# A change to a kernel

A Trainium2 kernel in raw Bass for eight cores. Each change is traced through the code before it is run; then its result is given, and at the end why.

## The inputs

From the reference program:

~~~python
kernel_name = 'mk_sandwich_d1_jaxref_1024_27425e'
def setup_inputs(seed: int = 0):
    np.random.seed(seed)
    _w = jnp.asarray
    def _L0_attn_setup():
        import jax, jax.numpy as jnp
        import numpy as np
        NUM_HEADS = 16
        WINDOW = 256
        def _sliding_window_attn(x, wq, wk, wv, wo):
            B, S, D = x.shape
            H, W = (NUM_HEADS, WINDOW)
            Dh = D // H
            nb = S // W
            def proj(w):
                y = (x @ w.T).reshape(B, nb, W, H, Dh)
                return y.transpose(0, 3, 1, 2, 4)
            q = proj(wq)
            k = proj(wk)
            v = proj(wv)
            zpad = jnp.zeros((B, H, 1, W, Dh), dtype=x.dtype)
            kpad = jnp.concatenate([zpad, k], axis=2)
            vpad = jnp.concatenate([zpad, v], axis=2)
            k2 = jnp.concatenate([kpad[:, :, :-1], kpad[:, :, 1:]], axis=3)
            v2 = jnp.concatenate([vpad[:, :, :-1], vpad[:, :, 1:]], axis=3)
            scores = jnp.einsum('bhjqd,bhjkd->bhjqk', q, k2) / jnp.sqrt(jnp.asarray(Dh, dtype=x.dtype))
            qi = jnp.arange(W)[:, None]
            ki = jnp.arange(2 * W)[None, :]
            band = (ki >= qi + 1) & (ki <= qi + W)
            kpos_ok = (jnp.arange(nb)[:, None, None] - 1) * W + ki[None] >= 0
            mask = band[None] & kpos_ok
            neg = jnp.finfo(scores.dtype).min
            scores = jnp.where(mask[None, None], scores, neg)
            attn = jax.nn.softmax(scores, axis=-1)
            out = jnp.einsum('bhjqk,bhjkd->bhjqd', attn, v2)
            out = out.transpose(0, 2, 3, 1, 4).reshape(B, S, D)
            return out @ wo.T
        key = jax.random.key(seed)
        k1, k2, k3, k4, k5 = jax.random.split(key, 5)
        B, S, D = (2, 4096, 1024)
        scale = 0.02
        return {'x': jax.random.normal(k1, (B, S, D), dtype=jnp.float32), 'wq': jax.random.normal(k2, (D, D), dtype=jnp.float32) * scale, 'wk': jax.random.normal(k3, (D, D), dtype=jnp.float32) * scale, 'wv': jax.random.normal(k4, (D, D), dtype=jnp.float32) * scale, 'wo': jax.random.normal(k5, (D, D), dtype=jnp.float32) * scale}
    _L0_attn_in = _L0_attn_setup()
    def _L0_ffn_setup():
        import jax, jax.numpy as jnp
        import numpy as np
        INPUT_SIZE = 1024
        OUTPUT_SIZE = 1024
        key = jax.random.key(seed)
        kx, kt, kp, ktn, kpn = jax.random.split(key, 5)
        x = jax.random.normal(kx, (8, 2048, INPUT_SIZE), dtype=jnp.float32)
        theta = jax.random.normal(kt, (INPUT_SIZE, OUTPUT_SIZE), dtype=jnp.float32) * 0.02
        phi = jax.random.normal(kp, (INPUT_SIZE, OUTPUT_SIZE), dtype=jnp.float32) * 0.02
        theta_noise = jax.random.normal(ktn, (INPUT_SIZE, OUTPUT_SIZE), dtype=jnp.float32) * 0.01
        phi_noise = jax.random.normal(kpn, (INPUT_SIZE, OUTPUT_SIZE), dtype=jnp.float32) * 0.01
        return {'x': x, 'theta': theta, 'phi': phi, 'theta_noise': theta_noise, 'phi_noise': phi_noise}
    _L0_ffn_in = _L0_ffn_setup()
    _d = {
        "L0_attn_x": _L0_attn_in["x"],
        "L0_attn_wq": _L0_attn_in["wq"],
        "L0_attn_wk": _L0_attn_in["wk"],
        "L0_attn_wv": _L0_attn_in["wv"],
        "L0_attn_wo": _L0_attn_in["wo"],
        "L0_ffn_theta": _L0_ffn_in["theta"],
        "L0_ffn_phi": _L0_ffn_in["phi"],
        "L0_ffn_theta_noise": _L0_ffn_in["theta_noise"],
        "L0_ffn_phi_noise": _L0_ffn_in["phi_noise"],
    }
    _x0 = _d["L0_attn_x"]
    _d["L0_attn_x"] = jax.random.normal(jax.random.fold_in(jax.random.key(seed), 1), (16, 2048, 1024), dtype=_x0.dtype)
    del _x0
    return _d
~~~

## The kernel

This version passes the check below. Parts that the changes do not touch are left out, as marked.

~~~python
import contextlib
import numpy as np
import ml_dtypes
import concourse.bass as bass
import concourse.mybir as mybir
from concourse.bass_utils import run_bass_kernel_spmd
F32 = mybir.dt.float32
BF16 = mybir.dt.bfloat16
AF = mybir.ActivationFunctionType
ALU = mybir.AluOpType
AX = mybir.AxisListType
D = 1024
DH = 64
W = 256
KC = 8
HP = 8
EPS = 1e-5
NEG = -1.0e30
HALF_PI_REST = float(np.float64(np.pi / 2) - np.float64(np.float32(np.pi / 2)))
class Ctr:
    def __init__(self, sem):
        self.sem = sem
        self.v = 0
class Prog:
    def __init__(self, ctr):
        self.ops = []
        self.ctr = ctr
        self.seen = {}
    def wait(self, *toks):
        for tok in toks:
            if tok is None:
                continue
            ctr, val = tok
            if self.seen.get(ctr, 0) < val:
                self.seen[ctr] = val
                self.ops.append((None, ctr.sem, val))
    def do(self, fn):
        self.ops.append((fn, None, 0))
    def inc(self, fn):
        self.ctr.v += 1
        self.ops.append((fn, self.ctr.sem, 1))
        return (self.ctr, self.ctr.v)
    def dma(self, ctr, out, in_):
        ctr.v += 16
        self.ops.append((lambda e: e.dma_start(out=out, in_=in_), ctr.sem, 16))
        return (ctr, ctr.v)
    def turn(self, ctr, out, in_):
        ctr.v += 16
        self.ops.append((lambda e: e.dma_start_transpose(out=out, in_=in_), ctr.sem, 16))
        return (ctr, ctr.v)
    def emit(self, eng):
        for fn, sem, n in self.ops:
            if fn is None:
                eng.wait_ge(sem, n)
            elif sem is None:
                fn(eng)
            else:
                fn(eng).then_inc(sem, n)
def build_nc(seqs=2, nblk=8):
    NB = seqs * nblk
    T = NB * W
    nc = bass.Bass("TRN2", target_bir_lowering=False, dynamic_dma_scratch_size=1024)
    x_d = nc.dram_tensor("x", [T, D], F32, kind="ExternalInput").ap()
    y_d = nc.dram_tensor("y", [T, D], F32, kind="ExternalOutput").ap()
    w_d = [nc.dram_tensor(n, [D, D], F32, kind="ExternalInput").ap()
           for n in ["wkT", "wqT", "wvT", "woT"]]
    tr_d = [[nc.dram_tensor(n, [D, D], F32, kind="ExternalInput").ap() for n in p]
            for p in [["tha", "thb"], ["pha", "phb"]]]
    mask_d = nc.dram_tensor("mask", [128, 256], F32, kind="ExternalInput").ap()
    eye_d = nc.dram_tensor("eye", [128, 128], F32, kind="ExternalInput").ap()
    cst_d = nc.dram_tensor("cst", [128, 8], F32, kind="ExternalInput").ap()
    x2_d = nc.dram_tensor("x2", [T, D], F32).ap()
    trig_d = nc.dram_tensor("trig", [2, 2, 128, KC * D], BF16).ap()
    sums_d = nc.dram_tensor("sums", [2, 2, 128, 8192], BF16).ap()
    with contextlib.ExitStack() as ctx:
        E = ctx.enter_context
        wreg = [E(nc.sbuf_tensor(f"wreg{i}", [128, 16384], BF16)) for i in range(4)]
        x_sb = E(nc.sbuf_tensor("x_sb", [128, 2048], F32))
        xth = E(nc.sbuf_tensor("xth", [128, 2048], BF16))
        xtl = E(nc.sbuf_tensor("xtl", [128, 2048], BF16))
        q_sb = E(nc.sbuf_tensor("q_sb", [128, 2048], F32))
        k_sb = E(nc.sbuf_tensor("k_sb", [128, 4096], F32))
        v_sb = E(nc.sbuf_tensor("v_sb", [128, 4096], F32))
        p_sb = E(nc.sbuf_tensor("p_sb", [128, 1536], F32))
        pt_sb = E(nc.sbuf_tensor("pt_sb", [128, 1536], F32))
        aoh = E(nc.sbuf_tensor("aoh", [128, 2048], BF16))
        aol = E(nc.sbuf_tensor("aol", [128, 2048], BF16))
        o_sb = E(nc.sbuf_tensor("o_sb", [128, 1024], F32))
        r_sb = E(nc.sbuf_tensor("r_sb", [128, 2048], F32))
        xnh = E(nc.sbuf_tensor("xnh", [128, 2048], BF16))
        mask = E(nc.sbuf_tensor("mask_s", [128, 256], F32))
        eye = E(nc.sbuf_tensor("eye_s", [128, 128], F32))
        cst = E(nc.sbuf_tensor("cst_s", [128, 8], F32))
        stats = E(nc.sbuf_tensor("stats", [128, 224], F32))
        bank = [E(nc.psum_tensor(f"pb{i}", [128, 512], F32)) for i in range(8)]
        DB, SB, TB, AB = (0, 1), (2, 3, 4), (5, 6), 7
        def new(name):
            return Ctr(E(nc.semaphore(name)))
        pe, dv, ac, po, sp = (Prog(new(n)) for n in ["s_pe", "s_dv", "s_ac", "s_po", "s_sp"])
# ... lines 100 to 110 left out
        c_y = [new(f"d_y{i}") for i in range(2)]
        c_ws = [new(f"d_ws{i}") for i in range(2)]
        c_xw = [new(f"d_xw{i}") for i in range(4)]
        tok = {}
        bfree = {b: () for b in range(8)}
        turn = {"d": 0, "s": 0, "banks": DB, "staged": True}
        def wh(r, kc, c0, n):
            return wreg[r][:, kc * 1024 + c0:kc * 1024 + c0 + n]
        def wl(r, kc, c0, n):
            return wreg[r][:, 8192 + kc * 1024 + c0:8192 + kc * 1024 + c0 + n]
        def dense_bank():
            b = turn["banks"][turn["d"] % len(turn["banks"])]
            turn["d"] += 1
            return b
        def load_x(src, blk, waits=()):
            sp.wait(*waits)
            for tt in range(2):
                r0 = blk * W + tt * 128
                tok["x", tt] = sp.dma(c_x[tt], x_sb[:, tt * 1024:(tt + 1) * 1024], src[r0:r0 + 128, :])
# ... lines 130 to 135 left out
        def ln_stats(src, base, i, waits):
            dv.wait(*waits)
            for h in range(2):
                o = base + i * 12 + h * 6
                t = dv.inc(lambda e, o=o, h=h: e.bn_stats(
                    stats[:, o:o + 6], src[:, h * 512:(h + 1) * 512]))
            return t
        def ln_rstd(base, n, t):
# ... lines 144 to 150 left out
            t = dv.inc(lambda e: e.tensor_scalar_add(
                stats[:, base + 28:base + 28 + n], mean[:, :, 1:2].rearrange("p n o -> p (n o)"), EPS))
            po.wait(t, t_const)
            return po.inc(lambda e: e.tensor_tensor(
                stats[:, base + 30:base + 30 + n], stats[:, base + 28:base + 28 + n], cst[:, 2:2 + n], ALU.pow))
        def ln_apply(dst, src, base, i, t):
            dv.wait(t)
            return dv.inc(lambda e: e.tensor_scalar(
                dst, src, stats[:, base + 24 + 2 * i:base + 25 + 2 * i],
                stats[:, base + 30 + i:base + 31 + i], op0=ALU.subtract, op1=ALU.mult))
        LN_X, LN_O, LN_M = 24, 64, (104, 144)
        def ln_x(split=True):
            halves = [x_sb[:, 0:1024], x_sb[:, 1024:2048]]
            st = {}
            def stat(i):
                st["t"] = ln_stats(halves[i], LN_X, i, [tok["x", i]])
            def rstd():
                st["t"] = ln_rstd(LN_X, 2, st["t"])
            def app(i):
                tok["xn", i] = (ln_apply(halves[i], halves[i], LN_X, i, st["t"]),)
            def high(i):
                hi = xnh[:, i * 1024:(i + 1) * 1024]
                ac.wait(*tok["xn", i], tok.get("xt_done"))
                tok["xn", i] = (ac.inc(lambda e: e.activation(hi, halves[i], AF.Copy)),)
            def low(i):
                hi = xnh[:, i * 1024:(i + 1) * 1024]
                lo = x_sb[:].bitcast(BF16)[:, i * 2048:i * 2048 + 1024]
                th = tok["xn", i][0]
                dv.wait(th)
                tl = dv.inc(lambda e: e.scalar_tensor_tensor(
                    lo, halves[i], 1.0, hi, op0=ALU.mult, op1=ALU.subtract))
                tok["xn", i] = (th, tl)
# ... lines 183 to 188 left out
        def xt_fill(f, waits):
            dsth, dstl = xts[0]
            b = TB[f % 2]
            pe.wait(*tok["xn", 0], *tok["xn", 1], t_const, *bfree[b])
            t = None
            for i in range(4):
# ... lines 195 to 208 left out
        def norm_first():
            base = (LN_X, LN_O)
            halves = [x_sb[:, 0:1024], x_sb[:, 1024:2048]]
            r0 = ln_rstd(base[0], 1, ln_stats(halves[0], base[0], 0, [tok["x", 0]]))
            t1 = ln_stats(halves[1], base[1], 0, [tok["x", 1]])
            tok["xn", 0] = (ln_apply(halves[0], halves[0], base[0], 0, r0),)
            r1 = ln_rstd(base[1], 1, t1)
            tok["xn", 1] = (ln_apply(halves[1], halves[1], base[1], 0, r1),)
        def xt_first():
# ... lines 218 to 235 left out
            tok["xt_pe"] = done[3]
        def xt_rows(par, waits):
            xlo = x_sb[:].bitcast(BF16)
            sp.wait(*waits, *tok["xn", 0], *tok["xn", 1])
            for tt in range(2):
                for dst, src in zip(xts[par], (xnh[:, tt * 1024:(tt + 1) * 1024],
                                               xlo[:, tt * 2048:tt * 2048 + 1024])):
                    out = dst.rearrange("p (k t) -> p k t", t=256)[:, :, tt * 128:(tt + 1) * 128]
                    t = sp.turn(c_xt[par], out, src)
            for f in range(4):
                tok["xt", par, f] = (t,)
            tok["xt_done"] = t
        def three(hi_a, lo_a, hi_b, lo_b):
            return [(hi_a, hi_b), (hi_a, lo_b), (lo_a, hi_b)]
        def kq_steps(g, m, which):
            st = {}
            def step(half):
                if half == 0:
                    st["b"] = dense_bank()
                    pe.wait(*tok["w", which], *bfree[st["b"]])
                b = st["b"]
                t = None
# ... lines 258 to 272 left out
        def kq_out(g, m, which, b, t):
            ac.wait(t, tok.get(("s", g - 1, m)))
            if which == 0:
                o = m * 512 + (g % 2) * 256
                dst = k_sb[:, o:o + 256]
                sc = 1.0
            else:
                dst = q_sb[:, m * 256:(m + 1) * 256]
                sc = 0.125
            te = ac.inc(lambda e: e.activation(dst, bank[b][:, 0:256], AF.Copy, scale=sc))
            bfree[b] = (te,)
            tok["kq", which, g, m] = te
        def v_steps(g, nh):
            st = {}
            def step(k2):
                if k2 == 0:
                    st["b"] = (dense_bank(), dense_bank())
                    pe.wait(*tok["w", 2], *bfree[st["b"][0]], *bfree[st["b"][1]])
                pe.wait(*tok["xt", 0, k2])
                last = [None, None]
# ... lines 293 to 306 left out
                if k2 == 3:
                    for tt in range(2):
                        b = st["b"][tt]
                        dst = v_sb[:, (g % 2) * 2048 + tt * 1024 + nh * 512:
                                   (g % 2) * 2048 + tt * 1024 + (nh + 1) * 512]
                        dv.wait(last[tt], tok.get(("av", g - 1, 4 * nh + 3)), tok.get("wo_hi"))
                        te = dv.inc(lambda e, b=b, dst=dst: e.tensor_copy(dst, bank[b][:]))
                        bfree[b] = (te,)
                        tok["v", g, nh] = te
            return [lambda k2=k2: step(k2) for k2 in range(4)]
        def o_steps(g, tt, nh):
            st = {}
            def step(third):
                if third == 0:
                    st["b"] = dense_bank()
                    pe.wait(*tok["w", 3], *tok["ao", g], *bfree[st["b"]])
                b = st["b"]
                pairs = []
                for kc in range(KC):
                    ah = aoh[:, kc * 256 + tt * 128:kc * 256 + (tt + 1) * 128]
                    al = aol[:, kc * 256 + tt * 128:kc * 256 + (tt + 1) * 128]
                    pairs += three(ah, al, wh(3, kc, nh * 512, 512), wl(3, kc, nh * 512, 512))
                t = None
                for i in range(8 * third, 8 * third + 8):
                    a, r = pairs[i]
                    f = lambda e, a=a, r=r, i=i: e.matmul(bank[b][:], a, r, start=(i == 0), stop=(i == 23))
                    if i == 23:
                        t = pe.inc(f)
                    else:
                        pe.do(f)
                if third == 2:
                    tok["o_pe", g] = t
                    ac.wait(t, tok.get("o_free"))
                    te = ac.inc(lambda e: e.activation(o_sb[:, nh * 512:(nh + 1) * 512], bank[b][:], AF.Copy))
                    bfree[b] = (te,)
                    if nh == 1:
                        later.extend(ln_o(g, tt, te))
            return [lambda k=k: step(k) for k in range(3)]
        def ln_o(g, tt, te):
            st = {"t": te}
            def stat():
                t = ln_stats(o_sb[:], LN_O, 0, [te])
                st["t"] = ln_rstd(LN_O, 1, t)
            def app():
                tn = ln_apply(o_sb[:], o_sb[:], LN_O, 0, st["t"])
                r = r_sb[:, tt * 1024:(tt + 1) * 1024]
                po.wait(tn, tok["r"])
                ta = po.inc(lambda e: e.tensor_tensor(r, r, o_sb[:], ALU.add))
                tok["o_free"] = ta
                r0 = g * W + tt * 128
                sp.wait(ta)
                tok["x2"] = sp.dma(c_x2, x2_d[r0:r0 + 128, :], r)
            return [stat, app]
        def tiles(g, qs):
            return (range(2 - qs, 3) if g % nblk == 0 else range(3))
        def unit(e, qs):
            return (2 * e + qs) * 384
        def scores(g, hp, qs):
# ... lines 365 to 368 left out
            turn["s"] += 2
            pe.wait(tok["kq", 0, g, hp], tok["kq", 1, g, hp], *bfree[sbk[0]], *bfree[sbk[1]])
            pieces = []
            k0 = 256 - qs * 128
# ... lines 373 to 391 left out
            for e2 in range(2):
# ... lines 393 to 401 left out
                tm = dv.inc(lambda e, e2=e2, sc=sc: e.tensor_reduce(
                    stats[:, col + e2:col + e2 + 1], sc, axis=AX.X, op=ALU.max, negate=True))
                ac.wait(tm, tok.get(("t", qs)))
                texp = ac.inc(lambda e, e2=e2, pu=pu, sc=sc: e.activation(
                    pu, sc, AF.Exp, bias=stats[:, col + e2:col + e2 + 1], scale=1.0,
# ... lines 407 to 409 left out
            tr = dv.inc(lambda e: e.reciprocal(stats[:, col + 4:col + 6], stats[:, col + 2:col + 4]))
            po.wait(texp, tr)
            for e2 in range(2):
                pu = p_sb[:, unit(e2, qs) + c0:unit(e2, qs) + c1]
                tok["p", e2, qs] = po.inc(lambda e, e2=e2, pu=pu: e.tensor_scalar(
                    pu, pu, stats[:, col + 4 + e2:col + 5 + e2], 1.0, op0=ALU.mult, op1=ALU.mult))
        def transposes(g, hp, qs):
            ps = tiles(g, qs)
            c0 = ps[0] * 128
            for e2 in range(2):
                u = unit(e2, qs)
                b = TB[e2]
                pe.wait(tok["p", e2, qs], *bfree[b])
                t = None
                for p in ps:
# ... lines 425 to 428 left out
                if e2 == 0:
                    ac.wait(t, tok.get("av_last"))
                    te = ac.inc(lambda e, dst=dst, src=src: e.activation(dst, src, AF.Copy))
                else:
                    dv.wait(t, tok.get("av_last"))
                    te = dv.inc(lambda e, dst=dst, src=src: e.tensor_copy(dst, src))
                bfree[b] = (te,)
                tok["pt", e2, qs] = te
        def attend(g, hp):
            j0 = g % nblk == 0
            b, h0 = AB, (hp % 2) * 256
            pe.wait(*(tok["pt", e2, qs] for e2 in range(2) for qs in range(2)))
            pe.wait(tok["v", g, hp // 4], *bfree[b])
            pv, cv = ((g - 1) % 2) * 2048, (g % 2) * 2048
            t = None
# ... lines 444 to 467 left out
        def attend_out(g, dh, dl, av):
            t = tok["av_last"]
            ac.wait(t, tok.get(("o_pe", g - 1)))
            th = ac.inc(lambda e: e.activation(dh, av, AF.Copy))
            dv.wait(t, th, tok.get(("o_pe", g - 1)))
            tl = dv.inc(lambda e: e.scalar_tensor_tensor(
                dl, av, 1.0, dh, op0=ALU.mult, op1=ALU.subtract))
            bfree[AB] = (th, tl)
            tok["ao", g] = (th, tl)
        def weight_load(which, c, stage, ctr, waits=()):
            src = w_d[which][c * 256:(c + 1) * 256, :].rearrange("(a p) d -> p a d", p=128)
            sp.wait(*waits)
            tok["wl", which, c] = sp.dma(ctr, stage.rearrange("p (a d) -> p a d", d=D), src)
        def tile_load(which, kc, stage, ctr):
            src = w_d[which][kc * 128:(kc + 1) * 128, :]
            tok["wl", which, kc // 2] = tok["wlt", kc] = sp.dma(ctr, stage, src)
        def tile_hi(which, kc, stage, waits=()):
            dh = wreg[which][:, kc * 1024:(kc + 1) * 1024]
            ac.wait(*waits)
            th = ac.inc(lambda e: e.activation(dh, stage, AF.Copy))
            tok["wh", which, kc // 2] = tok["wth", which, kc] = th
        def tile_lo(which, kc, stage):
            dh = wreg[which][:, kc * 1024:(kc + 1) * 1024]
            dl = wreg[which][:, 8192 + kc * 1024:8192 + (kc + 1) * 1024]
            th = tok["wth", which, kc]
            dv.wait(th)
            tl = dv.inc(lambda e: e.scalar_tensor_tensor(
                dl, stage, 1.0, dh, op0=ALU.mult, op1=ALU.subtract))
            tok["wt2", which, kc] = tok["wc", which, kc // 2] = tok["w", which] = (th, tl)
        def weight_hi(which, c, stage, waits=()):
            dh = wreg[which][:, c * 2048:(c + 1) * 2048]
            ac.wait(tok["wl", which, c], *waits)
            tok["wh", which, c] = ac.inc(lambda e: e.activation(dh, stage, AF.Copy))
        def weight_lo(which, c, stage, waits=()):
            dh = wreg[which][:, c * 2048:(c + 1) * 2048]
            dl = wreg[which][:, 8192 + c * 2048:8192 + (c + 1) * 2048]
            th = tok["wh", which, c]
            dv.wait(tok["wl", which, c], th, *waits)
            tl = dv.inc(lambda e: e.scalar_tensor_tensor(
                dl, stage, 1.0, dh, op0=ALU.mult, op1=ALU.subtract))
            tok["wc", which, c] = tok["w", which] = (th, tl)
        def weight_pair(which, c, stage, waits=()):
            weight_hi(which, c, stage, waits)
            weight_lo(which, c, stage, waits)
        def first_kq(which):
            t = [None] * 8
            for kc in range(KC):
# ... lines 515 to 517 left out
                for lows in range(2):
                    pe.wait(*((tl,) if lows else (th, *tok["xt", 0, kc // 2])))
                    for m in range(8):
                        if kc == 0 and lows == 0:
                            pe.wait(*bfree[m])
                        terms = three(wh(which, kc, m * 128, 128), wl(which, kc, m * 128, 128), xh, xl)
                        for i in ((2,) if lows else (0, 1)):
# ... lines 525 to 534 left out
        def trig_chunk(i):
            which, kc, c0 = i // 8, i % 8 // 2, i % 2 * 256
            a, b = r_sb[:, 0:1024], r_sb[:, 1024:2048]
            return [lambda: trig_load(which, kc, c0, a, b), lambda: None, lambda: None,
                    lambda: trig_sum(which, a, b), lambda: trig_sin(which, a, b),
                    lambda: (trig_high(b), quarter_sums(a, b, 0)),
                    lambda: (trig_low(b), trig_store(which, kc, c0), quarter_sums(a, b, 1)),
                    lambda: quarter_sums(a, b, 2), lambda: None,
                    lambda: trig_high(a), lambda: (trig_low(a), sums_store(which, kc, c0))]
        def trig_load(which, kc, c0, a, b):
            sp.wait(tok.get("x2"), tok.get("trig_free"), tok.get("wo_stage"))
            for n, dst in enumerate((a, b)):
                for i in range(2):
                    r0 = (kc + 4 * i) * 128
                    src = tr_d[which][n][r0:r0 + 128, :].rearrange("p (j c) -> p j c", j=2)[:, :, c0:c0 + 256]
                    tok["trig_in"] = sp.dma(
                        c_tl, dst[:, i * 512:(i + 1) * 512].rearrange("p (j c) -> p j c", j=2), src)
        def trig_sum(which, a, b):
            dv.wait(tok["trig_in"])
            if which == 0:
                t = dv.inc(lambda e: e.scalar_tensor_tensor(a, a, HALF_PI_REST, b, op0=ALU.add, op1=ALU.add))
            else:
                t = dv.inc(lambda e: e.tensor_add(a, a, b))
            tok["trig_sum"] = t
        def trig_sin(which, a, b):
            ac.wait(tok["trig_sum"], t_const)
            if which == 0:
                t = ac.inc(lambda e: e.activation(b, a, AF.Sin, bias=cst[:, 0:1], scale=1.0))
            else:
                t = ac.inc(lambda e: e.activation(b, a, AF.Sin))
            tok["trig_sin"] = t
        def quarter_sums(a, b, n):
            q = lambda v, i, w=1: v[:, i * 256:(i + w) * 256]
            dv.wait(tok["trig_sin"], tok.get("quarters"))
            if n == 0:
                right = b.rearrange("p (i j c) -> p i j c", j=2, c=256)[:, :, 1:2, :]
# ... lines 571 to 578 left out
        def trig_high(v):
            ac.wait(tok["trig_sin"], tok.get("quarters"), tok.get("o_free"), tok.get("trig_st"))
            tok["trig_hi"] = ac.inc(lambda e: e.activation(obf[:, 0:1024], v, AF.Copy))
        def trig_low(v):
            th = tok["trig_hi"]
            dv.wait(th)
            tok["trig_lo"] = dv.inc(lambda e: e.scalar_tensor_tensor(
                obf[:, 1024:2048], v, 1.0, obf[:, 0:1024], op0=ALU.mult, op1=ALU.subtract))
        def trig_store(which, kc, c0):
            sp.wait(tok["trig_hi"], tok["trig_lo"])
            for n in range(2):
                for i in range(2):
                    o = (kc + 4 * i) * D
                    dst = trig_d[which, n, :, o:o + D].rearrange("p (j c) -> p j c", j=2)[:, :, c0:c0 + 256]
                    src = obf[:, n * 1024 + i * 512:n * 1024 + (i + 1) * 512].rearrange("p (j c) -> p j c", j=2)
                    tok["trig_st"] = sp.dma(c_ts, dst, src)
            tok["o_free"] = tok["trig_st"]
        def sums_store(which, kc, c0):
            tok["trig_free"] = tok["trig_lo"]
            sp.wait(tok["trig_hi"], tok["trig_lo"])
            for n in range(2):
                dst = sums_d[which, n].rearrange("p (q k) -> p q k", q=4)[:, :, kc * 512 + c0:kc * 512 + c0 + 256]
                src = obf[:, n * 1024:(n + 1) * 1024].rearrange("p (q c) -> p q c", q=4)
                tok["trig_st"] = sp.dma(c_ts, dst, src)
            tok["o_free"] = tok["trig_st"]
        def load_res(g):
            sp.wait(tok.get("x2"), tok.get("trig_free"), tok.get("wo_stage"))
            for tt in range(2):
                r0 = g * W + tt * 128
                tok["r"] = sp.dma(c_r, r_sb[:, tt * 1024:(tt + 1) * 1024], x_d[r0:r0 + 128, :])
        f32v = wreg[2][:].bitcast(F32)
        res = [f32v[:, 0:2048], f32v[:, 2048:4096]]
        sq, mg = f32v[:, 4096:6144], f32v[:, 6144:8192]
        def load_trig(waits):
            sp.wait(*waits)
            for r in range(2):
                for n in range(2):
                    tok["wt", r] = sp.dma(c_cs[r], wreg[r][:, n * 8192:(n + 1) * 8192], trig_d[r, n])
        def load_resid2(b):
            sp.wait(tok.get(("y", b % 2)))
            for tt in range(2):
                r0 = b * W + tt * 128
                tok["res", b % 2] = sp.dma(c_res[b % 2], res[b % 2][:, tt * 1024:(tt + 1) * 1024],
                                           x2_d[r0:r0 + 128, :])
        def f_steps(b, tt, nh, r):
            st = {}
            fh, fl = xts[b % 2]
            def step(third):
                if third == 0:
                    st["b"] = dense_bank()
                    pe.wait(tok["wt", r], *bfree[st["b"]])
                bk = st["b"]
                pairs = []
# ... lines 632 to 644 left out
                if third == 2:
                    o = tt * 1024 + nh * 512
                    dst = (sq if r == 0 else mg)[:, o:o + 512]
                    tok["f_pe", b % 2] = t
                    ac.wait(t, tok.get(("mg", tt, nh)))
                    te = ac.inc(lambda e: e.activation(dst, bank[bk][:], AF.Square))
                    bfree[bk] = (te,)
# ... lines 652 to 659 left out
        def ln_m(b, tt, nh, fin, m, sqh, te):
            st = {}
            def root():
                dv.wait(te)
                t = dv.inc(lambda e: e.tensor_add(m, m, sqh))
                ac.wait(t)
                st["t"] = ac.inc(lambda e: e.activation(m, m, AF.Sqrt))
            def stat():
                dv.wait(st["t"])
                o = LN_M[tt] + nh * 6
                st["t"] = dv.inc(lambda e: e.bn_stats(stats[:, o:o + 6], m))
                if fin:
                    st["t"] = ln_rstd(LN_M[tt], 1, st["t"])
            def app():
                row = tt * 1024
                dst = res[b % 2][:, row:row + 1024]
                both = mg[:, row:row + 1024]
                r0 = b * W + tt * 128
                for h in (1, 0):
                    mh, rh = both[:, h * 512:(h + 1) * 512], dst[:, h * 512:(h + 1) * 512]
                    tn = ln_apply(mh, mh, LN_M[tt], 0, st["t"])
                    q = (dv, po)[h]
                    q.wait(tn, tok["res", b % 2])
                    ta = q.inc(lambda e, rh=rh, mh=mh: e.tensor_tensor(rh, rh, mh, ALU.add))
                    tok["mg", tt, h] = ta
                for h in (0, 1):
                    sp.wait(tok["mg", tt, h])
                    tok["y", b % 2] = sp.dma(c_y[b % 2], y_d[r0:r0 + 128, h * 512:(h + 1) * 512],
                                             dst[:, h * 512:(h + 1) * 512])
            return [root, stat, app] if fin else [root, stat]
        def ffn(b):
            out = []
            for tt in range(2):
                for nh in range(2):
                    for r in range(2):
                        out += f_steps(b, tt, nh, r)
            return out
        pbf, ptbf, wbf = p_sb[:].bitcast(BF16), pt_sb[:].bitcast(BF16), wreg[3][:]
        qrt = [((pbf[:, 0:1536], pbf[:, 1536:3072]), (aoh[:], aol[:])),
               ((ptbf[:, 0:1536], ptbf[:, 1536:3072]), (xth[:], xtl[:]))]
        sums = [(wbf[:, 0:8192], wbf[:, 8192:16384]), (k_sb[:].bitcast(BF16), v_sb[:].bitcast(BF16))]
        hold = [q_sb[:, i * 512:(i + 1) * 512] for i in range(4)]
        T1, T3, T2, T4 = range(4)
        def load_sums(r, waits):
            sp.wait(*waits)
            for n in range(2):
                tok["ws", r] = sp.dma(c_ws[r], sums[r][n], sums_d[r, n])
        def rows_parts(b):
            halves = [x_sb[:, 0:1024], x_sb[:, 1024:2048]]
            a11, a12, a21, a22 = (x_sb[:, i * 512:(i + 1) * 512] for i in range(4))
            s1, s2, s3, s4 = (r_sb[:, i * 512:(i + 1) * 512] for i in range(4))
            alo, slo = x_sb[:].bitcast(BF16), r_sb[:].bitcast(BF16)
            (dah, dal), (dsh, dsl) = qrt[b % 2]
            st = {}
            def stat(i):
                st["t"] = ln_stats(halves[i], LN_X, i, [tok["x", i]])
            def rstd():
                st["r"] = ln_rstd(LN_X, 2, st["t"])
            def app(i):
                st["xn", i] = ln_apply(halves[i], halves[i], LN_X, i, st["r"])
            def diff(out, i0, i1, op, *waits):
                dv.wait(*waits)
                return dv.inc(lambda e: e.tensor_tensor(out, i0, i1, op))
            def sums12():
                t = diff(s1, a21, a22, ALU.add, st["xn", 1], *tok["s_rows"])
                st["s", 0] = diff(s2, s1, a11, ALU.subtract, t)
            def sums34():
                diff(s3, a11, a21, ALU.subtract, st["xn", 0])
                st["s", 1] = diff(s4, a12, s2, ALU.subtract, st["s", 0])
            def high(key, dst, src, *waits):
                ac.wait(*waits)
                st["h", key] = ac.inc(lambda e: e.activation(dst, src, AF.Copy))
            def low(key, dst, src, hi, *waits):
                dv.wait(st["h", key], *waits)
                st["l", key] = dv.inc(lambda e: e.scalar_tensor_tensor(
                    dst, src, 1.0, hi, op0=ALU.mult, op1=ALU.subtract))
            def high_a():
                high("a", xnh[:, 0:1024], halves[0], st["xn", 0], tok["a_rows"])
            def high_a2():
                high("a2", xnh[:, 1024:1536], a22, st["xn", 1])
            def high_s(q):
                c = slice(q * 1024, (q + 1) * 1024)
                high(("s", q), obf[:, c], r_sb[:, c], st["s", q], *tok["s_rows"])
            def low_a():
                low("a", alo[:, 0:1024], halves[0], xnh[:, 0:1024], st["s", 1])
            def low_a2():
                low("a2", alo[:, 1024:1536], a22, xnh[:, 1024:1536], st["l", "a"])
            def low_s(q):
                c = slice(q * 1024, (q + 1) * 1024)
                low(("s", q), slo[:, c], r_sb[:, c], obf[:, c], st["s", 1], *([st["l", ("s", 0)]] if q else []))
            def turn_a():
                sp.wait(tok["wino", b % 2], st["h", "a"], st["l", "a"], st["h", "a2"], st["l", "a2"])
                for n, (c, w) in enumerate(((0, 1024), (1024, 512))):
                    for dst, src in ((dah, xnh), (dal, alo)):
                        tok["aw", n] = sp.turn(
                            c_xw[n], dst[:, c:c + w].rearrange("p (k t) -> p k t", t=128), src[:, c:c + w])
                tok["a_rows"] = tok["aw", 1]
                st["a_in"] = [tok["aw", 0], tok["aw", 1]]
            def turn_s(q):
                c = slice(q * 1024, (q + 1) * 1024)
                sp.wait(st["h", ("s", q)], st["l", ("s", q)])
                for dst, src in ((dsh, obf), (dsl, slo)):
                    tok["sw", q] = sp.turn(
                        c_xw[2 + q], dst[:, c].rearrange("p (k t) -> p k t", t=128), src[:, c])
            def ends():
                tok["s_rows"] = (tok["sw", 0], tok["sw", 1])
                for p in range(3):
                    tok["wx", b % 2, "a", p] = tok["aw", p // 2]
                for p in range(4):
                    tok["wx", b % 2, "s", p] = tok["sw", p // 2]
                if b + 1 < NB:
                    load_x(x2_d, b + 1, st["a_in"])
            return [lambda: stat(0), lambda: stat(1), rstd, lambda: app(0),
                    lambda: (app(1), high_a()), lambda: (sums12(), high_a2()),
                    lambda: (sums34(), high_s(0)), lambda: (low_a(), high_s(1)),
                    lambda: (low_a2(), turn_a()), lambda: (low_s(0), turn_s(0)),
                    lambda: (low_s(1), turn_s(1), ends())]
        def wino(b):
            par = b % 2
            bk, st = {}, {}
            def product(r, name, xp, wp):
                first = (r, name) not in bk
                if first:
                    bk[r, name] = dense_bank()
                    pe.wait(*bfree[bk[r, name]])
                bank_ = bank[bk[r, name]]
                kind, p = xp
                xh, xl = qrt[par][kind == "s"]
                pe.wait(tok["wx", par, kind, p], tok["wt", r])
                if wp[0] == "t":
                    pe.wait(tok["ws", r])
                t = None
                for kc in range(4):
                    c = p * 512 + kc * 128
                    if wp[0] == "t":
                        o = wp[1] * 2048 + kc * 512
                        ws_h, ws_l = (v[:, o:o + 512] for v in sums[r])
                    else:
                        ws_h, ws_l = (f(r, kc + 4 * wp[1], wp[2] * 512, 512) for f in (wh, wl))
                    for i, (a, w) in enumerate(three(xh[:, c:c + 128], xl[:, c:c + 128], ws_h, ws_l)):
                        f = lambda e, a=a, w=w, s=(first and kc == 0 and i == 0), z=(kc == 3 and i == 2): \
                            e.matmul(bank_[:], a, w, start=s, stop=z, skip_group_check=not first)
                        if kc == 3 and i == 2:
                            t = pe.inc(f)
                        else:
                            pe.do(f)
                return t
            def keep(r, name, n, t):
                ac.wait(t, tok.get(("hold", n)))
                src, dst = bank[bk[r, name]], hold[n]
                te = ac.inc(lambda e: e.activation(dst, src[:], AF.Copy))
                st["keep", n] = te
                return te
            def part(r, tt, nh):
                o = tt * 1024 + nh * 512
                return (sq, mg)[r][:, o:o + 512]
            def square(r, tt, nh, src, t):
                dst = part(r, tt, nh)
                ac.wait(t, tok.get(("mg", tt, nh)))
                te = ac.inc(lambda e: e.activation(dst, src, AF.Square))
                if r == 1:
                    later.extend(ln_m(b, tt, nh, nh != tt, dst, part(0, tt, nh), te))
                return te
            def total(r, name, n, tt, nh, t):
                dst, src = part(r, tt, nh), bank[bk[r, name]]
                dv.wait(t, st["keep", n], tok.get(("mg", tt, nh)))
                te = dv.inc(lambda e: e.tensor_tensor(dst, src[:], hold[n], ALU.add))
                tok["hold", n] = te
                square(r, tt, nh, dst, te)
                return te
            def p1(r):
                t = product(r, "a", ("a", 0), ("b", 0, 0))
                st["p1", r] = keep(r, "a", r, t)
            def p2(r):
                t = product(r, "c", ("a", 1), ("b", 1, 0))
                bfree[bk[r, "c"]] = (total(r, "c", r, 0, 0, t),)
            def p6(r):
                pe.wait(st["p1", r])
                t = product(r, "a", ("s", 1), ("t", T2))
                st["u2", r] = keep(r, "a", 2 + r, t)
            def p7(r):
                t = product(r, "b", ("s", 2), ("t", T3))
                st["p7", r] = keep(r, "b", r, t)
            def p5(r):
                pe.wait(st["u2", r])
                t = product(r, "a", ("s", 0), ("t", T1))
                st["c22", r] = total(r, "a", r, 1, 1, t)
            def p4(r):
                pe.wait(st["p7", r])
                t = product(r, "b", ("a", 2), ("t", T4))
                bfree[bk[r, "b"]] = (total(r, "b", 2 + r, 1, 0, t),)
            def p3(r):
                pe.wait(st["c22", r])
                t = product(r, "a", ("s", 3), ("b", 1, 1))
                bfree[bk[r, "a"]] = (square(r, 0, 1, bank[bk[r, "a"]][:], t),)
                tok["wino", par] = t
            return [lambda f=f, r=r: f(r) for f in (p1, p2, p6, p7, p5, p4, p3) for r in range(2)]
        def next_rows(b):
            if b + 1 < NB:
                xt_rows((b + 1) % 2, [tok.get(("f_pe", (b + 1) % 2)), tok["s", NB - 1, 7]])
                if b + 2 < NB:
                    load_x(x2_d, b + 2, [tok["xt_done"], tok["x2"]])
                load_resid2(b + 1)
        def run(steps, n):
            for _ in range(min(n, len(steps))):
                steps.pop(0)()
        f32o, f32w = wreg[3][:].bitcast(F32), wreg[2][:].bitcast(F32)
        st_a = [(f32o[:, i * 2048:(i + 1) * 2048], c_w[i]) for i in range(4)]
        st_b = [(f32w[:, i * 2048:(i + 1) * 2048], c_wb[i]) for i in range(4)]
        tiles0 = [st_a[0][0][:, i * 1024:(i + 1) * 1024] for i in range(2)]
        for kc, ctr in ((0, c_w[0]), (1, c_w[5])):
            tile_load(0, kc, tiles0[kc], ctr)
        for c in range(1, 4):
            weight_load(0, c, *st_a[c])
        for c in range(4):
            weight_load(1, c, *st_b[c])
        norm_first()
        xt_first()
        for kc in range(2):
            tile_hi(0, kc, tiles0[kc], [tok["wlt", kc]])
            tile_lo(0, kc, tiles0[kc])
# ... lines 881 to 897 left out
        steps = v_steps(0, 0)
# ... lines 899 to 904 left out
        def wo_tile(kc, low):
            c, h = kc // 2, kc % 2
            stage = st_o[c % 2][0][:, h * 1024:(h + 1) * 1024]
            if low:
                tile_lo(3, kc, stage)
                tok["wo_hi"], tok["wo_stage"] = tok["w", 3]
            else:
                tile_hi(3, kc, stage, [tok["wl", 3, c], *(x for i in range(4) for x in tok["wc", 2, i])])
        def wo_parts(k0):
            return ([lambda: wo_tile(k0, False)]
                    + [lambda k=k: (wo_tile(k, True), wo_tile(k + 1, False)) for k in range(k0, k0 + 3)]
                    + [lambda: wo_tile(k0 + 3, True)])
# ... lines 917 to 920 left out
        for g in range(NB):
            last = g == NB - 1
            for s in range(HP):
# ... lines 924 to 942 left out
                def fill(f):
                    if s == 0 and g == 0 and NB > 1:
                        xt_fill(f, [tok.get(("v_pe", f))])
                def nxt(qs):
                    if s < 7:
                        scores(g, s + 1, qs)
                    elif not last:
                        scores(g + 1, 0, qs)
                def go(n):
                    if later:
                        later.pop(0)()
                    run(dense, n)
# ... lines 955 to 984 left out
                    elif NB > 1:
                        load_x(x2_d, 1, [*gone, tok["x2"]])
                if s == 2 and g > 0:
                    chunks = range((g - 1) * 16 // (NB - 2), min(g * 16 // (NB - 2), 16))
                    for i in chunks:
                        later += trig_chunk(i)
                    done = 5 if len(chunks) < 2 else 6
                if s == done:
                    while later:
                        later.pop(0)()
                    load_res(g)
                if s == (2 if last else done) and NB > 1:
                    later += ln_x()
                if s == 7 and g == NB - 2:
                    load_trig([tok["trig_st"], tok["kq", 0, g + 1, 7], tok["kq", 1, g + 1, 7]])
                if s == 1 and last:
                    sp.wait(tok["v", g, 1])
                    load_resid2(0)
                if s == 6 and last:
                    while later:
                        later.pop(0)()
                    next_rows(0)
        load_sums(1, [tok["av_last"]])
        steps = ffn(1)
        run(steps, 3)
        for n, f in enumerate(o_steps(NB - 1, 0, 0) + o_steps(NB - 1, 0, 1)
                              + o_steps(NB - 1, 1, 0) + o_steps(NB - 1, 1, 1)):
            f()
            if later:
                later.pop(0)()
        load_sums(0, [tok["o_pe", NB - 1]])
        while later:
            run(steps, 1)
            later.pop(0)()
        turn["banks"] = DB + SB[:2]
        tok["wino", 0] = tok["wino", 1] = tok["o_pe", NB - 1]
        tok["s_rows"], tok["a_rows"] = (tok["x2"], tok["o_free"]), tok["xt_done"]
        rows = rows_parts(2)
        run(steps, len(steps) - 17)
        while steps:
            run(steps, 1)
            run(rows, 1)
            if later:
                later.pop(0)()
        turn["banks"] = tuple(range(8))
        for b in range(2, NB):
            load_resid2(b)
            rows = rows_parts(b + 1) if b + 1 < NB else []
            for n, f in enumerate(wino(b)):
                f()
                if later:
# ... lines 1036 to 1038 left out
        while later:
            later.pop(0)()
        sp.wait(tok["y", 0], tok.get(("y", 1)))
        block = E(nc.Block())
        @block.sync
        def _(e):
            sp.emit(e)
        @block.tensor
        def _(e):
            pe.emit(e)
        @block.vector
        def _(e):
            dv.emit(e)
        @block.scalar
        def _(e):
            ac.emit(e)
        @block.gpsimd
        def _(e):
            po.emit(e)
    return nc
def _host_consts():
    qi = np.arange(128)[:, None]
    ki = np.arange(128)[None, :]
    mask = np.zeros((128, 256), dtype=np.float32)
    mask[:, 0:128] = np.where(ki >= qi + 1, 0.0, NEG)
    mask[:, 128:256] = np.where(ki <= qi, 0.0, NEG)
    eye = np.eye(128, dtype=np.float32)
    cst = np.zeros((128, 8), dtype=np.float32)
    cst[:, 0] = np.pi / 2
    cst[:, 2:4] = -0.5
    return mask, eye, cst
def make_in_map(x_shard, wq, wk, wv, wo, tha, thb, pha, phb):
    mask, eye, cst = _host_consts()
# ... lines 1072 to 1099 left out
    res = run_bass_kernel_spmd(nc, in_maps, core_ids=list(range(n_cores)))
# ... lines 1101 to 1104 left out
~~~

## The check

Each version is built for the chip and then run in the instruction-level simulator with its race detector on. The run must end, and the outputs must be finite and agree with the reference within bounds. A version can fail by a data race, a semaphore race, a deadlock, NaN or inf, wrong values, a read of memory that it has not written, or a refusal by the build. The simulator fills memory that was never written with NaN and refuses most reads of bytes that still belong to an earlier tile.

## Change 1, to the kernel above

~~~diff
--- before.py
+++ after.py
@@ -698,7 +698,7 @@
         qrt = [((pbf[:, 0:1536], pbf[:, 1536:3072]), (aoh[:], aol[:])),
                ((ptbf[:, 0:1536], ptbf[:, 1536:3072]), (xth[:], xtl[:]))]
         sums = [(wbf[:, 0:8192], wbf[:, 8192:16384]), (k_sb[:].bitcast(BF16), v_sb[:].bitcast(BF16))]
-        hold = [q_sb[:, i * 512:(i + 1) * 512] for i in range(4)]
+        hold = [v[:, i * 512:(i + 1) * 512] for v, n in ((q_sb, 4), (x_sb, 2)) for i in range(n)]
         T1, T3, T2, T4 = range(4)
         def load_sums(r, waits):
             sp.wait(*waits)
@@ -777,7 +777,8 @@
         def wino(b):
             par = b % 2
             bk, st = {}, {}
-            def product(r, name, xp, wp):
+            end = b == NB - 1
+            def product(r, name, xp, wp, c0=0, c1=512):
                 first = (r, name) not in bk
                 if first:
                     bk[r, name] = dense_bank()
@@ -793,12 +794,12 @@
                     c = p * 512 + kc * 128
                     if wp[0] == "t":
                         o = wp[1] * 2048 + kc * 512
-                        ws_h, ws_l = (v[:, o:o + 512] for v in sums[r])
+                        ws_h, ws_l = (v[:, o + c0:o + c1] for v in sums[r])
                     else:
-                        ws_h, ws_l = (f(r, kc + 4 * wp[1], wp[2] * 512, 512) for f in (wh, wl))
+                        ws_h, ws_l = (f(r, kc + 4 * wp[1], wp[2] * 512 + c0, c1 - c0) for f in (wh, wl))
                     for i, (a, w) in enumerate(three(xh[:, c:c + 128], xl[:, c:c + 128], ws_h, ws_l)):
                         f = lambda e, a=a, w=w, s=(first and kc == 0 and i == 0), z=(kc == 3 and i == 2): \
-                            e.matmul(bank_[:], a, w, start=s, stop=z, skip_group_check=not first)
+                            e.matmul(bank_[:, c0:c1], a, w, start=s, stop=z, skip_group_check=not first)
                         if kc == 3 and i == 2:
                             t = pe.inc(f)
                         else:
@@ -839,11 +840,13 @@
                 st["u2", r] = keep(r, "a", 2 + r, t)
             def p7(r):
                 t = product(r, "b", ("s", 2), ("t", T3))
-                st["p7", r] = keep(r, "b", r, t)
+                if end:
+                    ac.wait(tok["a_rows"])
+                st["p7", r] = keep(r, "b", 4 + r if end else r, t)
             def p5(r):
                 pe.wait(st["u2", r])
                 t = product(r, "a", ("s", 0), ("t", T1))
-                st["c22", r] = total(r, "a", r, 1, 1, t)
+                st["c22", r] = total(r, "a", 4 + r if end else r, 1, 1, t)
             def p4(r):
                 pe.wait(st["p7", r])
                 t = product(r, "b", ("a", 2), ("t", T4))
@@ -853,6 +856,49 @@
                 t = product(r, "a", ("s", 3), ("b", 1, 1))
                 bfree[bk[r, "a"]] = (square(r, 0, 1, bank[bk[r, "a"]][:], t),)
                 tok["wino", par] = t
+            def p3_part(q):
+                r, c0, c1 = 1, q * 256, (q + 1) * 256
+                pe.wait(st["c22", r])
+                t = product(r, "a", ("s", 3), ("b", 1, 1), c0, c1)
+                m, n = part(1, 0, 1)[:, c0:c1], part(0, 0, 1)[:, c0:c1]
+                src = bank[bk[r, "a"]][:, c0:c1]
+                ac.wait(t, tok["mg", 0, 1])
+                te = ac.inc(lambda e: e.activation(m, src, AF.Square))
+                dv.wait(te)
+                te = dv.inc(lambda e: e.tensor_add(m, m, n))
+                ac.wait(te)
+                te = ac.inc(lambda e: e.activation(m, m, AF.Sqrt))
+                dv.wait(te)
+                o = LN_M[0] + 6 + q * 6
+                st["m"] = dv.inc(lambda e: e.bn_stats(stats[:, o:o + 6], m))
+            def last_row():
+                o = LN_M[0]
+                dv.wait(st["m"])
+                t = dv.inc(lambda e: e.bn_aggr(stats[:, o + 24:o + 26], stats[:, o:o + 18]))
+                dv.wait(t)
+                t = dv.inc(lambda e: e.tensor_scalar_add(stats[:, o + 28:o + 29], stats[:, o + 25:o + 26], EPS))
+                po.wait(t)
+                t = po.inc(lambda e: e.tensor_tensor(
+                    stats[:, o + 30:o + 31], stats[:, o + 28:o + 29], cst[:, 2:3], ALU.pow))
+                r0 = b * W
+                row = mg[:, 0:1024]
+                sums_of = []
+                for h, q in ((1, dv), (0, po)):
+                    mh = row[:, h * 512:(h + 1) * 512]
+                    q.wait(t)
+                    sums_of.append((h, q.inc(lambda e, mh=mh: e.tensor_scalar(
+                        mh, mh, stats[:, o + 24:o + 25], stats[:, o + 30:o + 31],
+                        op0=ALU.subtract, op1=ALU.mult))))
+                for h, tn in sums_of:
+                    c = slice(h * 512, (h + 1) * 512)
+                    rh, mh = res[par][:, c], row[:, c]
+                    dv.wait(tn, tok["res", par])
+                    ta = dv.inc(lambda e, rh=rh, mh=mh: e.tensor_tensor(rh, rh, mh, ALU.add))
+                    sp.wait(ta)
+                    tok["y", par] = sp.dma(c_y[par], y_d[r0:r0 + 128, c], rh)
+            if end:
+                return ([lambda f=f, r=r: f(r) for f in (p1, p6, p7, p5, p4, p2) for r in range(2)]
+                        + [lambda: p3(0), lambda: p3_part(0), lambda: (p3_part(1), last_row())])
             return [lambda f=f, r=r: f(r) for f in (p1, p2, p6, p7, p5, p4, p3) for r in range(2)]
         def next_rows(b):
             if b + 1 < NB:
@@ -1006,9 +1052,11 @@
                     next_rows(0)
         load_sums(1, [tok["av_last"]])
         steps = ffn(1)
+        outs = (o_steps(NB - 1, 0, 0) + o_steps(NB - 1, 0, 1) + steps[3:6]
+                + o_steps(NB - 1, 1, 0) + o_steps(NB - 1, 1, 1))
+        steps = steps[:3] + steps[6:]
         run(steps, 3)
-        for n, f in enumerate(o_steps(NB - 1, 0, 0) + o_steps(NB - 1, 0, 1)
-                              + o_steps(NB - 1, 1, 0) + o_steps(NB - 1, 1, 1)):
+        for f in outs:
             f()
             if later:
                 later.pop(0)()
~~~

### Trace

1. Hunks in order.
- `hold` gains entries 4, 5 = `x_sb[:, 0:512]`, `x_sb[:, 512:1024]`.
- `wino`: `end = b == NB - 1` (b = 15); `product` takes `c0, c1` and slices weights and the PSUM output.
- `p7`/`p5`: in the last block they use `hold[4 + r]`, with `ac.wait(tok["a_rows"])`.
- New `p3_part(q)`: half-bank matmuls into `bk[1,"a"]`, Square, add, Sqrt, `bn_stats` at `LN_M[0] + 6 + 6q`.
- New `last_row`: `bn_aggr`, rstd, normalisation on DVE and Pool, residual add, y DMAs on `c_y[1]`.
- Last block order: p1, p6, p7, p5, p4, p2, p3(0), p3_part(0), p3_part(1).
- Tail of attention: `steps[3:6]` of `ffn(1)` moves between the tt=0 and tt=1 `o_steps`.

2. Tail interleave. `turn["banks"]` is DB = (0, 1). `steps[:3]` is one whole group (tt0, nh0, r0), `steps[3:6]` the whole group r=1. Each group takes a bank at third 0, waits on `bfree`, and sets `bfree` at third 2 before the next group starts, so the banks alternate cleanly. The moved group writes `mg[:, 0:512]`, a view of `wreg[2]`, after `ac.wait(t, tok.get(("mg", tt, nh)))`. `later` is popped at most once per entry, now at most 15 times. `run(steps, len(steps) - 17)` still leaves 17 steps, enough for the 11 `rows` parts.

3. `hold[4+r]` in `x_sb`. In block 15 `rows = []`, so `rows_parts` does not run, and `ends()` of rows_parts(15) skips `load_x` as b+1 = 16. Last readers of `x_sb`: transposes from `alo` on `c_xw[0]`, `c_xw[1]`. `tok["a_rows"]` is `tok["aw", 1]` only, covering `alo[1024:1536]` = fp32 columns 512–767. Is `aw 0` (fp32 columns 0–511, hold[4]) covered? `p1` runs `pe.wait(tok["wx", par, "a", 0])`, which is `aw 0`; `keep` waits on the PE token of p7, issued later on PE. Closed. DVE readers of columns 768–1023 (`sums34`, `low_a`) precede `turn_a` through `st["l","a"]`, `st["l","a2"]`. hold[4+r] is written by `keep` in p7 before `total` in p5 reads it, via `st["keep", n]`.

4. Hold values in the new order. hold[r] keeps P1 until p2; hold[2+r] keeps U2 for p4; hold[4+r] keeps P7 for p5. No slot is overwritten early. p7's `st["keep", 4+r]` does not clobber `st["keep", r]`.

5. Banks. Six banks per block from eight in rotation: a0, a1, b0, b1, c0, c1 are distinct. Each first use waits on `bfree`. Accumulation with `start=False` onto bank "a" continues; no other `start=True` hits that bank, so the written bits stay set and the half-width matmuls add on columns 0–255, then 256–511.

6. `later` in the new order. Entries come from `square(r=1)`: p5(1) gives ln_m(tt1, nh1, fin False); p4(1) gives (tt1, nh0, fin True); p2(1) gives (tt0, nh0, fin False). Pops, one per step at least (lines 1036–1038 are left out): leftovers from block 14's p3(1) [root, stat, app] pop after p1(0), p1(1), p6(0). After p5(1): root11; p4(0): stat11; p4(1): root10; p2(0): stat10; p2(1): app10; p3(0): root00; p3_part(0): stat00. So stat00, which writes `stats[104:110]`, is traced on DVE before `last_row`. `bn_aggr` waits on `st["m"]`, a later `s_dv` count than stat00, so that write is covered.

7. Stats columns. o = 104: entries at 104–109, 110–115, 116–121; `bn_aggr` reads 104:122, writes 128:130; var+eps at 132, rstd at 134. LN_M[1] = 144 is untouched. All 18 columns are written before the read. The entries now cover 512, 256 and 256 elements; how `bn_aggr` weighs unequal counts, the Trainium skill does not say. This is a possible value fault, held open.

8. PSUM bank `bk[1,"a"]` across the two halves. p3_part(0): PE waits `st["c22", 1]`, issues 12 matmuls into columns 0–255, the last with `pe.inc`, token T. ACT waits T and issues `activation(m, src, AF.Square)` reading `bank[:, 0:256]`, token A. A is given only to `dv.wait(te)`.
p3_part(1): PE waits are `pe.wait(st["c22", r])` (already seen), `tok["wx", par, "s", 3]` and `tok["wt", r]` (already seen). `first` is False, so no `bfree` wait, and p3_part never sets `bfree`. The 12 matmuls into columns 256–511 follow T directly on the PE queue.
Question: does any line order ACT's read of columns 0–255 before PE's write of columns 256–511? Between the two calls only `later.pop(0)()` runs, which is stat00 on DVE; it adds no PE wait. Both ACT's Square and PE's next matmuls are released by the same event, completion of T's matmul. The output is [128, 256] fp32, all four quadrants, 1 KiB halves of the same 2 KiB bank.
The Trainium skill, "PSUM — Partial Sum Buffer", states that two engines on one bank and quadrant at once collide even at disjoint columns, and that guarding must be by bank rather than by address. Twelve matmuls of 256 columns run for over a microsecond, and the Square starts right at T, so the overlap occurs on any realistic schedule. This is an unordered TensorE write against a ScalarE read of one bank: a PSUM bank conflict.

9. Rest of p3_part. `m` = `mg[512+c0 : 512+c1]`, guarded by `tok["mg", 0, 1]` from block 14's app; `n` = `sq` written by p3(0)'s Square on ACT, earlier on `s_ac` than `te`, so `dv.wait(te)` covers it. Add, Sqrt and `bn_stats` each wait on their producer. The second Square waits on the second PE token.

10. `last_row`. Pool's `tensor_scalar` on `mg[0:512]` has SBUF operands only and waits on its own pow token; root00's Sqrt is ordered through stat00, `bn_aggr`, the eps add and pow. `cst[:, 2:3]` holds −0.5, and Pool saw `t_const` earlier. The adds wait on `tn` and `tok["res", 1]`. The y DMAs on `c_y[1]` add 32 after app10's 32; the final `sp.wait(tok["y", 0], tok.get(("y", 1)))` waits for the full total, which only all four completions reach. No cycle of waits appears.

11. Weighing. The build has no new allocation and no illegal operand in the printed lines. Steps 2–6, 9 and 10 close. The fault in step 8 has no closing line and arises as soon as the last block reaches p3_part(1), before `bn_aggr` in step 7 could affect any value. The remaining doubt is whether the detector treats disjoint columns of one bank as a conflict; the check lists bank conflicts among races. The forecast is a data race between the Square reading `bank[bk[1,"a"]][:, 0:256]` and the matmuls writing `[:, 256:512]`.

Verdict before the run: it fails with a data race (chance of passing: 14 in 100).

### Result

The version failed with a data race.

~~~text
PsumBankConflict: PSUM bank conflict (core 0): Activation READ(pb7) and the earlier PE WRITE(pb7) both use PSUM bank 7, partitions 0-31, and nothing orders them: the earlier instruction is PE instruction #15100 and engine Activation is only synchronized with PE instructions through #15088.
Prior Instruction I-17969 :  PE Matmult out=[dt.float32@pb7_set+256:[[512, 128], [1, 256]]] in=[dt.bfloat16@wreg1_set+7936:[[16384, 128], [1, 256]], dt.bfloat16@xtl_set+1920:[[2048, 128], [1, 128]]] start_tensor_calc=False stop_tensor_calc=True tile_size=(128, 128) tile_position=(0, 0)  update:S[s_pe]++1
Current Instruction I-26781 : ACT Activation out=[dt.float32@wreg2_set+6656:[[8192, 128], [1, 256]]] in=[dt.float32@pb7_set:[[512, 128], [1, 256]], 0, 1, 0] func=ActivationFunctionType.Square  update:S[s_ac]++1
~~~

## Trying a fix

Step 8 found it: the reading Activation is the Square of p3_part(0) on pb7 columns 0-255; PE #15100 is the last matmul of p3_part(1) at pb7+256, and #15088, the ACT engine's last synchronized PE instruction, ends the first half.

~~~diff
--- before.py
+++ after.py
@@ -865,4 +865,5 @@
                 ac.wait(t, tok["mg", 0, 1])
                 te = ac.inc(lambda e: e.activation(m, src, AF.Square))
+                st["c22", r] = te
                 dv.wait(te)
                 te = dv.inc(lambda e: e.tensor_add(m, m, n))
~~~

The second call's pe.wait(st["c22", r]) now waits for the first Square, so pb7 is written only after that read. The Square depends on the first half and older tokens alone, so no wait cycle arises. The half-width split stays. Open risks: how bn_aggr weighs entries of 512, 256 and 256 elements, and pops in left-out lines 1036 to 1038. Both look small. Chance of passing: 88 in 100.

The patched version passed the check.

The run confirms that the wait closes the reported conflict without a deadlock or a second fault; the patched version was not run on a chip. The patch cures the fault: the second half's matmuls are held until the first Square has read the bank. It gives up the overlap of those matmuls with that Square. The half-width split stays, and the first half's add, Sqrt and `bn_stats` may still overlap the second half's matmuls.

## Why change 1 failed

The rule is in the Trainium skill, "PSUM — Partial Sum Buffer": two engines on one bank and quadrant at once collide even at disjoint columns, so the guard goes by bank and quadrant, or simply by bank, and not by address. The unsplit `p3` was safe because its Square followed the last matmul into the bank and its token went into `bfree`, on which the bank's next user waits.

By that page, an overlap on a chip raises `PSUM_COLLISION` (status 1004) and colliding reads mostly return wrong data; not run on a chip.

The trace in hindsight. Step 8 decided it. One sentence in it is false: PE's next matmuls are not released by the completion of T's matmul, since they carry no wait on T and simply follow it on the PE queue; the finding does not rest on that sentence. Step 8's claim of overlap "on any realistic schedule" is a timing estimate, not run; the missing wait alone carries the finding.

The message settles step 11's doubt: disjoint columns of one bank count as a conflict. Step 11 is false where it says that the check lists bank conflicts among races: the printed check names a data race and a semaphore race and no bank conflict; the result shows that one is counted as a data race.

Step 7's second suspect, `bn_aggr` over entries of 512, 256 and 256 elements, also stands in the patched version, so it does not break the simulator's bounds; that settles nothing about the chip. Step 2 rested on left-out `f_steps` lines, and step 6 on the left-out pop in the block loop.

To carry over. When a change splits one PSUM bank into column ranges so that evacuation overlaps later matmuls, check that each later matmul group on the same bank and quadrant is ordered after the previous read there, by a wait on that read's token or on one that follows from it; disjoint columns give no protection.
